# A change to a kernel

A Trainium2 kernel in Tile. Each change is traced through the code before it is run; then its result is given, and at the end why.

## The inputs

From the reference program:

~~~python
kernel_name = 'mk_xattn_ffn_d2_seqx_r4_1d46a8'
~~~

The reference program's inputs, by name, type and shape:

~~~text
x: float32 [2, 1024, 256]
ctx_1024: float32 [2, 77, 256]
fside_1x1xSxS2_0: float32 [1, 1, 1024, 77]
mask_BxSxS2_if1: int32 [2, 1024, 77]
L0_xattn_Wq: float32 [256, 256]
L0_xattn_Wk: float32 [256, 256]
L0_xattn_Wv: float32 [256, 256]
L0_xattn_Wo: float32 [256, 256]
L0_ffn_router_w: float32 [32, 256]
L0_ffn_router_bias: float32 [32]
L0_ffn_gate_w: float32 [32, 128, 256]
L0_ffn_up_w: float32 [32, 128, 256]
L0_ffn_down_w: float32 [32, 256, 128]
L0_ffn_sgate_w: float32 [512, 256]
L0_ffn_sup_w: float32 [512, 256]
L0_ffn_sdown_w: float32 [256, 512]
L1_xattn_Wq: float32 [256, 256]
L1_xattn_bq: float32 [256]
L1_xattn_Wk: float32 [256, 256]
L1_xattn_bk: float32 [256]
L1_xattn_Wv: float32 [256, 256]
L1_xattn_bv: float32 [256]
L1_xattn_Wo: float32 [256, 256]
L1_xattn_bo: float32 [256]
L1_ffn_gate_w: float32 [8, 256]
L1_ffn_gate_b: float32 [8]
L1_ffn_expert_bias: float32 [8]
L1_ffn_w1: float32 [8, 256, 1024]
L1_ffn_b1: float32 [8, 1024]
L1_ffn_w2: float32 [8, 1024, 256]
L1_ffn_b2: float32 [8, 256]
~~~

## The kernel

This version passes the check below. Parts that the changes do not touch are left out, as marked.

~~~python
from contextlib import ExitStack
import concourse.bass as bass
import concourse.bass_isa as bass_isa
import concourse.tile as tile
from concourse import mybir
from concourse.masks import make_identity
from concourse._compat import with_exitstack
F32 = mybir.dt.float32
I32 = mybir.dt.int32
BF16 = mybir.dt.bfloat16
F16 = mybir.dt.float16
AF = mybir.ActivationFunctionType
ALU = mybir.AluOpType
AX = mybir.AxisListType
PSUM = bass.MemoryType.PSUM
P = 128
D = 256
KC = D // P
B = 2
S = 1024
N = B * S
NT = N // P
TPB = S // P
NB = N // 512
H = 16
DH = D // H
HG = 8
NG = H // HG
SK = 77
RW = HG * SK
NV = (RW + P - 1) // P
E0, F0, HS0, TOPK = 32, 128, 512, 4
E1, F1 = 8, 1024
NS0 = N * TOPK // P + E0 - 1
NS1 = N // P + E1 - 1
NP = H // 2
KR = 3 * 2 * DH
VW = DH + 1
# ... lines 39 to 44 stand in the diff
EPS = 1e-5
class Step:
    def __init__(self, eng, cost, need=(), acq=(), rel=(), ev=(), lat=0.0, wait=True):
        self.eng, self.cost, self.lat, self.wait = eng, cost, lat, wait
        self.need, self.acq, self.rel, self.ev = need, acq, rel, ev
def _on(eng):
    return lambda cost, **k: Step(eng, cost, **k)
PE, ACT, DVE, POOL, SYNC = (_on(e) for e in ("pe", "act", "dve", "pool", "sync"))
HOP = 0.14
FAR = 1e9
class Plan:
    def __init__(self, caps, slack=0.0):
        self.slack = slack
        self.bufs = {k: [0.0] * n for k, n in caps.items()}
        self.events, self.free, self.chains = {}, {}, []
    def add(self, prio, gen, after=0.0):
        c = [prio, gen, after, None]
        self.advance(c)
        self.chains.append(c)
# ... lines 64 to 68 left out
    def start(self, c):
        st = c[3]
        t = max(c[2], self.free.get(st.eng, 0.0))
        for e in st.need:
# ... lines 73 to 76 left out
    def run(self):
        while True:
            self.chains = [c for c in self.chains if c[3] is not None]
            if not self.chains:
                return max(self.free.values())
            starts = [(self.start(c), c[0], n) for n, c in enumerate(self.chains)]
            first = {}
            for t, _, n in starts:
                e = self.chains[n][3].eng
                first[e] = min(t, first.get(e, FAR))
            best = {}
            for t, prio, n in starts:
                e = self.chains[n][3].eng
                if t <= first[e] + self.slack:
                    best[e] = min(best.get(e, (FAR, 0, 0.0)), (prio, n, t))
            t, n = min((b[2], b[1]) for b in best.values())
            c = self.chains[n]
            assert t < FAR, [(c[0], c[3].eng, c[3].need, c[3].acq) for c in self.chains]
            st = c[3]
            for b in st.acq:
                self.bufs[b].remove(min(self.bufs[b]))
            self.free[st.eng] = t + st.cost
            end = t + st.cost + st.lat + HOP
            for b in st.rel:
                self.bufs[b].append(end)
            for e in st.ev:
                self.events[e] = end
            c[2] = end if st.wait else t
            self.advance(c)
@with_exitstack
def tile_xattn_ffn(ctx: ExitStack, tc: tile.TileContext, t_in, out):
    nc = tc.nc
    const = ctx.enter_context(tc.tile_pool(name="const", bufs=1))
    small = ctx.enter_context(tc.tile_pool(name="small", bufs=4))
    dram = ctx.enter_context(tc.tile_pool(name="dram", bufs=1, space=bass.MemoryType.DRAM))
    hd = dram.tile([N, D + E0], F32, tag="hd", name="hd")
    hx = dram.tile([N, 2 * D], F32, tag="hx", name="hx")
    yd = dram.tile([NS0 * P, D], F32, tag="yd", name="yd")
    x = const.tile([P, NT, D], F32, tag="x", name="x")
    ctxT = const.tile([P, KC, B, SK], F32, tag="ctx", name="ctx")
    def load_x(t0, t1):
        nc.sync.dma_start(x[:, t0:t1, :], t_in["x"][:, t0:t1, :])
    ident = const.tile([P, P], F32, tag="ident", name="ident")
    make_identity(nc, ident)
    nhalf = const.tile([P, 8], F32, tag="nhalf", name="nhalf")
    nc.gpsimd.memset(nhalf, -0.5)
    hp = small.tile([P, 1], I32, tag="hp", name="hp", bufs=1)
    nc.gpsimd.iota(hp, pattern=[[0, 1]], base=0, channel_multiplier=1)
    nc.vector.tensor_scalar(hp, hp, 4, 1, ALU.arith_shift_right, ALU.bitwise_and)
    pmask = const.tile([P, 2], F32, tag="pmask", name="pmask")
    nc.vector.tensor_copy(pmask[:, 1:2], hp)
    nc.vector.tensor_scalar(pmask[:, 0:1], pmask[:, 1:2], -1.0, 1.0, ALU.mult, ALU.add)
    selk = const.tile([P, 4, 2, KR], F16, tag="selk", name="selk")
# ... lines 130 to 134 left out
    vm = const.tile([P, B * NG, VC // VW], F32, tag="vm", name="vm")
    selv = const.tile([SK, NV, P], F16, tag="selv", name="selv")
# ... lines 137 to 163 left out
        yield DVE(0.5, ev=["selv"])
# ... lines 165 to 207 left out
    def ln_begin(t0, nt):
        d = dict(t0=t0, nt=nt)
        for nm, sh in (("st", [P, nt, 6]), ("mv", [P, nt, 2]), ("v", [P, nt]), ("r0", [P, nt]), ("q", [P, nt])):
            d[nm] = small.tile(sh, F32, tag=f"ln{nm}{nt}", name="ln" + nm)
# ... lines 212 to 281 left out
        yield SYNC(0.1, lat=3.0)
# ... lines 283 to 296 left out
    def attn_prep(l, o, ap, wk, bank, tag, w, maski=None):
# ... lines 298 to 302 left out
        yield PE(2.1, acq=[tag])
# ... lines 304 to 338 left out
        yield ACT(0.5, ev=["sq"])
        k16 = wk.tile([P, 2, NG, B * SK], F16, tag="k16", name="k16", bufs=1)
        nc.scalar.activation(k16[:, 0], kT, AF.Copy, scale=sk)
        yield DVE(0.4, rel=[tag] if l == 0 else [])
# ... lines 343 to 363 left out
        yield PE(3.4, acq=[tag])
# ... lines 365 to 385 left out
        yield DVE(0.6, rel=[tag] if l == 0 else [])
# ... lines 387 to 411 left out
        yield ACT(0.6, ev=["wo"])
        nc.scalar.activation(w[:, 3], w[:, 3], AF.Copy, scale=iv)
    ATT_BUFS = dict(mm=2, sc=2, po=1, r=1, a=5, p16=3, pT=5, lnh=2, hT=2, q16=2, QS=2, oN=3, oT=3, route=2, rlnh=2, ln=4, ssg=2, h16=1)
    def attention(l, op, sli, pools, plan, add_y=None):
        work, ps_mm, ps_sc, ps_o, ps_r = pools
# ... lines 417 to 420 left out
        p16s = [work.tile([P, 2, NV * P], F16, tag=f"p16_{i}", name="p16", bufs=1) for i in range(3)]
        for p16 in p16s:
            nc.gpsimd.memset(p16[:, :, RW:], 0.0)
        turns = [0]
        def gathers(t):
            for k in range(TOPK):
                yield POOL(
                    1.04, need=[] if k else ["yd"], lat=1.8, ev=[("gx", t)] if k == TOPK - 1 else [],
                )
                nc.gpsimd.indirect_dma_start(
                    x[:, t, :], None, yd,
                    bass.IndirectOffsetOnAxis(ap=sli[:, t, k : k + 1], axis=0),
                    compute_op=ALU.add,
                )
        def block(m):
            t0 = BT * m
            for i in range(BT):
# ... lines 438 to 446 left out
                if i == 0:
                    d = ln_begin(t0, BT)
                ln_stats(d, i)
            yield from ln_roots(d)
            yield ACT(0.99, acq=["lnh"], rel=["ln"])
            h = work.tile([P, BT, D], F32, tag="lnh", name="lnh", bufs=2)
            for i in range(BT):
                ln_apply(d, i, h[:, i, :])
            yield PE(0.43, acq=["mm"], rel=["lnh"])
            pt = ps_mm.tile([P, BT, KC, P], F32, tag="mm", name="pt")
            for i in range(BT):
                for kc in range(KC):
                    nc.tensor.transpose(pt[:, i, kc, :], h[:, i, kc * P : (kc + 1) * P], ident)
            yield ACT(0.48, acq=["hT"], rel=["mm"])
            hT = work.tile([P, BT, KC, P], F32, tag="hT", name="hT", bufs=2)
            nc.scalar.copy(hT, pt)
            yield PE(1.92, acq=["mm"], rel=["hT"])
            pq = ps_mm.tile([P, NG, BW], F32, tag="mm", name="pq")
            for g in range(NG):
                for kc in range(KC):
                    nc.tensor.matmul(
                        pq[:, g, :].rearrange("p (i c) -> p i c", i=BT),
                        op["wq"][:, kc, g * P : (g + 1) * P], hT[:, :, kc, :],
# ... lines 470 to 476 left out
            yield ACT(0.57, need=["sq"], acq=["q16"])
            q16 = work.tile([P, 2, NG, BW], F16, tag="q16", name="q16", bufs=2)
            nc.scalar.activation(q16[:, 0], pq, AF.Copy, scale=op["sq"])
            yield DVE(0.66, rel=["mm"])
            nc.vector.scalar_tensor_tensor(q16[:, 1], pq, op["sq"], q16[:, 0], ALU.mult, ALU.subtract)
            c = slice(m * BW, (m + 1) * BW)
# ... lines 483 to 487 left out
            for i, hl in enumerate((0, 0, 1)):
# ... lines 489 to 491 left out
        def unit(t, g):
            u = t * NG + g
            m = t // BT
            yield PE(
                0.51, need=["KS0", "KS1", ("QS", m)] + ([("sc", u - 1)] if u else []), acq=["sc"],
                ev=[("sc", u)], rel=["QS"] if u % per == per - 1 else [],
            )
            KS, q = op["KS"], QS[m]
            sc = ps_sc.tile([P, HG, P], F32, tag="sc", name="sc")
            c = slice((t % BT) * P, (t % BT + 1) * P)
            for i in range(2):
                for j in range(2):
                    pr = 4 * g + 2 * i + j
                    nc.tensor.matmul(
                        sc[:, 2 * (2 * i + j) : 2 * (2 * i + j) + 2, :SK], q[:, pr, c],
# ... lines 507 to 509 left out
                if l == 1:
                    nc.tensor.matmul(
                        sc[:, 4 * i : 4 * i + 4, :SK], ident_b,
                        op["mask"][:, t : t + 1, :].to_broadcast([P, HG // 2, SK]),
                        start=False, stop=True,
                    )
            sck = sc[:, :, :SK]
            mx = small.tile([P, HG], F32, tag="mx", name="mx", bufs=8)
            mxb = mx[:, :, None].to_broadcast([P, HG, SK])
            if l == 0:
                yield DVE(0.71, acq=["a"], rel=["sc"])
                a = work.tile([P, HG, SK], F32, tag="a", name="a", bufs=5)
                nc.vector.scalar_tensor_tensor(
                    a, sck, op["beta"], op["bias"][:, t % TPB, None, :].to_broadcast([P, HG, SK]),
# ... lines 524 to 527 left out
                yield POOL(1.31)
                nc.gpsimd.tensor_tensor(a, a, mxb, ALU.subtract)
            else:
                yield DVE(0.71)
                nc.vector.tensor_reduce(mx, sck, AX.X, ALU.max)
                yield DVE(0.71, acq=["a"], rel=["sc"])
                a = work.tile([P, HG, SK], F32, tag="a", name="a", bufs=5)
                nc.vector.tensor_tensor(a, sck, mxb, ALU.subtract)
            yield ACT(0.7)
            nc.scalar.activation(a, a, AF.Exp, scale=1.0 if l == 0 else op["beta"])
            af = a.rearrange("p h k -> p (h k)")
            yield ACT(0.61, acq=["p16"])
# ... lines 540 to 547 stand in the diff
            yield PE(0.37, need=["VB"], acq=["po"], rel=["pT"])
            qi = (t // TPB) * NG + g
            VB = op["VB"]
            po = ps_o.tile([P, HG, VW], F32, tag="po", name="po")
            pf = po.rearrange("p h d -> p (h d)")
            order = [(j, 0, 0) for j in (0, 2, 4, 1, 3)]
            order += [(j, a, b) for j in range(NV) for a, b in ((0, 1), (1, 0))]
            for n, (j, a, b) in enumerate(order):
                r = min(P, RW - j * P)
# ... lines 557 to 565 left out
            yield DVE(
                0.2, acq=["oN"] if g == 0 else [], need=[("o", u - 1)] if g else [],
# ... lines 568 to 571 left out
            nc.vector.tensor_tensor(
                outs[t][:, g * P : (g + 1) * P].rearrange("p (h d) -> p h d", d=DH),
                po[:, :, :DH], rs[:, :, None].to_broadcast([P, HG, DH]), ALU.mult,
            )
        def output(t):
            yield PE(0.22, need=[("o", t * NG + g) for g in range(NG)], acq=["mm"], rel=["oN"])
            o = outs.pop(t)
            pt = ps_mm.tile([P, KC, P], F32, tag="mm", name="pt")
            for kc in range(KC):
                nc.tensor.transpose(pt[:, kc, :], o[:, kc * P : (kc + 1) * P], ident)
            yield ACT(0.27, acq=["oT"], rel=["mm"])
            oT = work.tile([P, KC, P], F32, tag="oT", name="oT")
            nc.scalar.copy(oT, pt)
            yield PE(1.4, need=["wo"], acq=["mm"], rel=["oT"])
            pw = ps_mm.tile([P, D], F32, tag="mm", name="pw")
            for kc in range(KC):
                nc.tensor.matmul(
                    pw, oT[:, kc, :], op["wo"][:, kc, :], start=(kc == 0), stop=False
                )
            if l == 1:
                nc.tensor.matmul(pw, ones_b[:, :P], op["bo3"], start=False, stop=False)
# ... lines 593 to 608 stand in the diff
        yield PE(0.3, acq=[tag], need=["consts"] + ([("ms", g - 1)] if g else []))
        R = ps.tile([P, nt, ne], F32, tag="mm", name="R")
        mms = [(0, ustr, mk)]
        for t in range(nt - 1):
            mms.append((
                t + 1, ones_b[:, :P],
                mask[:, t0 + t : t0 + t + 1, :].to_broadcast([P, nt - 1 - t, ne]),
            ))
        for q in range(g):
            mms.append((0, ones_b[:, :P], k["msum"][:, q, None, :].to_broadcast([P, nt, ne])))
        for n, (t, a, b) in enumerate(mms):
            nc.tensor.matmul(R[:, t:, :], a, b, start=(n == 0), stop=(n == len(mms) - 1))
        big = 0.17 if kk > 1 else 0.1
        yield DVE(big, ev=[("ms", g)])
        with nc.allow_low_precision(reason="integers up to 16"):
# ... lines 624 to 626 left out
        yield DVE(big, rel=[tag])
# ... lines 628 to 630 left out
        m = work.tile([P, nt, 8], F32, tag=f"mr{ne}", name="mr", bufs=2)
        if kk > 1:
            V = work.tile([P, nt, ne], F32, tag=f"Vr{ne}", name="Vr", bufs=2)
            nc.vector.tensor_tensor(V, mk, ebase[:, None, :].to_broadcast([P, nt, ne]), ALU.mult)
# ... lines 635 to 643 left out
        pi = work.tile([P, nt, kk], I32, tag=f"pi{ne}", name="pi", bufs=2)
# ... lines 645 to 647 left out
        yield DVE(0.08, ev=[("pf", g)])
        pf = work.tile([P, nt * kk], F16, tag=f"pf{ne}", name="pf", bufs=2)
        nc.vector.tensor_copy(pf, pi.rearrange("p t k -> p (t k)"))
        k["pf"][g] = pf
    def home(k, t0, nt, m, work):
        ts = slice(t0, t0 + nt)
# ... lines 654 to 656 left out
        nc.vector.tensor_tensor(e, mk, rev[:, None, :].to_broadcast([P, nt, E1]), ALU.mult)
# ... lines 658 to 661 left out
        j = work.tile([P, nt], I32, tag="hmj", name="hmj", bufs=2)
# ... lines 663 to 671 left out
        nc.vector.scalar_tensor_tensor(q, j, float(E1 - 1), r, ALU.add, ALU.subtract)
        yield DVE(0.08)
        nc.vector.tensor_tensor(q, q, k["go"][:, ts], ALU.mult)
        yield DVE(0.08, ev=[("at", t0)])
        nc.vector.tensor_tensor(k["at"][:, ts], q, r, ALU.add)
    def places(k, g, t0, nt):
# ... lines 678 to 681 left out
        yield DVE(size, need=[("pf", g), "consts"])
        nc.vector.tensor_tensor(
            oa, iota_e[:, :, : nt * kk], pf[g][:, None, :].to_broadcast(sh), ALU.is_equal
        )
        yield DVE(size, ev=[("oa", g)], rel=["route"])
# ... lines 687 to 691 left out
        nc.vector.tensor_tensor(oa, oa, tk[:, None, :].to_broadcast(sh), ALU.mult)
    def slots(k, ng, work, ps, tag):
        ne, kk, ns, mask = k["ne"], k["kk"], k["ns"], k["mask"]
        yield PE(0.3, acq=[tag])
        cnt = ps.tile([ne, P], F32, tag="mm", name="cnt")
# ... lines 697 to 700 left out
        yield DVE(0.2, rel=[tag])
        ci = work.tile([ne, P], I32, tag=f"ci{ne}", name="ci", bufs=1)
# ... lines 703 to 709 left out
        cb = work.tile([ne, P], BF16, tag=f"cb{ne}", name="cb", bufs=1)
        nc.vector.tensor_copy(cb, ci)
        yield PE(0.3, acq=[tag])
        po = ps.tile([P, 2, ne], F32, tag="mm", name="po")
        nc.tensor.matmul(po, cb, uu[:ne, :, :ne], start=True, stop=True)
        yield DVE(0.15, rel=[tag])
        off = work.tile([P, 2, ne], F32, tag=f"off{ne}", name="off", bufs=1)
        if kk > 1:
            nc.vector.tensor_copy(off, po)
# ... lines 719 to 724 stand in the diff
        ce = work.tile([P, ne], F32, tag=f"ce{ne}", name="ce", bufs=1)
        nc.vector.tensor_scalar(ce, off[:, 1, :], iota_p, None, ALU.is_le)
        es_ = work.tile([P, 1], F32, tag=f"es{ne}", name="es", bufs=1)
        V = work.tile([P, NT, ne], F16 if kk > 1 else F32, tag=f"V{ne}", name="V", bufs=1)
        ob_ = off[:, 0:1, :].to_broadcast([P, NT, ne])
# ... lines 730 to 739 left out
        nc.vector.tensor_scalar(es_, es_, float(ne - 1), None, ALU.min)
        yield PE(0.3, acq=[tag], ev=["pe"], wait=False)
        pe = ps.tile([1, P], F32, tag="mm", name="pe")
        nc.tensor.matmul(pe, es_, ident, start=True, stop=True)
        sf = work.tile([P, NT * kk], F16, tag=f"sf{ne}", name="sf", bufs=1)
        if kk > 1:
# ... lines 746 to 752 left out
            si = work.tile([P, NT, kk], I32, tag=f"si{ne}", name="si", bufs=1)
# ... lines 754 to 756 left out
        else:
            yield DVE(0.08)
            nc.vector.tensor_tensor(m[:, :, 1], m[:, :, 0], k["go"], ALU.mult)
            yield DVE(0.08, need=[("at", RUNS[-1][0])])
            nc.vector.tensor_tensor(sf, m[:, :, 1], k["at"], ALU.add)
        yield DVE(0.2, need=["pe"], rel=[tag], wait=False)
        nc.vector.tensor_copy(k["ei"], pe)
        parts = [
            (g, i, min(8, nt * kk)) for g, (_, nt) in enumerate(RUNS) for i in range(0, nt * kk, 8)
        ]
        for q, (g, i0, n) in enumerate(parts):
            yield DVE(ns * n * 0.00055, acq=["ob"])
            ob = k["pool"].tile([P, 2, D], F32, tag="lnh", name="ob", bufs=2)
            ob = ob.rearrange("p a d -> p (a d)").bitcast(F16)[:, : ns * n]
            ob = ob.rearrange("p (s n) -> p s n", n=n)
            c0 = RUNS[g][0] * kk + i0
            nc.vector.tensor_tensor(
                ob, iota_e[:, :ns, :n], sf[:, None, c0 : c0 + n].to_broadcast([P, ns, n]),
# ... lines 775 to 777 left out
            yield PE(0.06 * n, need=[("oa", g)], acq=[] if q else [tag], rel=["ob"], wait=last)
            if q == 0:
                mp = ps.tile([P, ns], F32, tag="mm", name="mp")
# ... lines 781 to 785 left out
        yield DVE(0.17, rel=[tag])
# ... lines 787 to 789 left out
    def slot_tiles(pool, ne, kk, ns):
        k = dict(ne=ne, kk=kk, ns=ns, pf={}, pool=pool)
        if kk > 1:
            k["sli"] = const.tile([P, NT, kk], I32, tag=f"sli{ne}", name="sli")
        else:
            k["go"] = pool.tile([P, NT], F32, tag="go", name="go")
            k["at"] = pool.tile([P, NT], F32, tag="at", name="at")
# ... lines 797 to 802 stand in the diff
        k["oa"] = [
            pool.tile([P, P, nt * kk], F16, tag=f"oa{ne}_{g}", name="oa")
            for g, (_, nt) in enumerate(RUNS)
        ]
        return k
    def shared_weights(o, wk, wsh, wr):
# ... lines 809 to 816 left out
        yield POOL(0.5)
        nc.gpsimd.partition_all_reduce(m[:, 1, :], m[:, 0, :], P, bass_isa.ReduceOp.absmax)
        sc, inv = yield from pow2(m[:, 1, :], pers, "wss", 2.0 ** -60)
# ... lines 820 to 824 left out
        sh, ih = yield from pow2(gu, pers, "shs", 2.0 ** -60)
# ... lines 826 to 832 left out
        yield DVE(0.3, ev=["wr"])
# ... lines 834 to 837 left out
        nc.vector.tensor_scalar(rf[0], wr, sc[:, 3:4], None, ALU.mult)
        nc.vector.scalar_tensor_tensor(rf[1], wr, sc[:, 3:4], rf[0], ALU.mult, ALU.subtract)
        for i in range(3):
            for c in (slice(0, 512), slice(512, 1024)):
                yield ACT(0.6)
                nc.scalar.activation(wsh[:, i, c], wsh[:, i, c], AF.Copy, scale=sc[:, i : i + 1])
                yield ACT(0.5)
                nc.scalar.copy(w16[:, 0, i, c], wsh[:, i, c])
                yield POOL(1.1, ev=["w16"] if i == 2 and c.start else [])
                nc.gpsimd.tensor_tensor(
                    w16[:, 1, i, c], wsh[:, i, c], w16[:, 0, i, c], ALU.subtract
                )
    HL = ((0, 0), (0, 1), (1, 0))
    def turned(h, ps):
        pt = ps.tile([P, 2, D], F32, tag="mm", name="pt")
# ... lines 853 to 858 left out
    def ln_steps(t0, nt):
        for i in range(nt):
            yield DVE(0.34, need=[("x", t0 + i)], acq=[] if i else ["route"])
# ... lines 862 to 864 left out
        yield from ln_roots(d)
        return d
    def route0(k, t0, nt, hT, work, ps, tag, late):
        o, sc, G, m8, mask = k["sw"], k["sc"], k["G"], k["m8"], k["mask"]
        d = yield from ln_steps(t0, nt)
        for i in range(0, nt, 2):
# ... lines 871 to 876 left out
            yield PE(0.43, acq=[tag], rel=["rlnh"])
            pt = turned(h, ps)
            yield ACT(0.57)
            hi = hT[:, i : i + 2, 0].rearrange("p i c n -> p i (c n)")
            nc.scalar.activation(hi, pt, AF.Copy, scale=2.0 ** 11)
            yield DVE(0.66, rel=[tag], ev=[("hT", t0 // 4)] if i + 2 == nt else [])
            nc.vector.scalar_tensor_tensor(
                hT[:, i : i + 2, 1].rearrange("p i c n -> p i (c n)"), pt, 2.0 ** 11, hi,
                ALU.mult, ALU.subtract,
            )
        yield PE(0.7, need=["wr"], acq=[tag])
        pl = ps.tile([P, nt, E0], F32, tag="mm", name="pl")
        for i in range(nt):
            for n, (a, b) in enumerate(HL):
                for kc in range(KC):
                    nc.tensor.matmul(
                        pl[:, i, :], hT[:, i, a, kc, :], o["wr"][:, b, kc, :],
# ... lines 894 to 896 left out
        ts = slice(t0, t0 + nt)
        yield DVE(0.26, rel=[tag])
        s = work.tile(sh, F32, tag="rs", name="rs", bufs=2)
        nc.vector.scalar_tensor_tensor(
            s, pl, o["il"], o["rb"][:, None, :].to_broadcast(sh), ALU.mult, ALU.add
# ... lines 902 to 906 left out
        nc.vector.tensor_tensor(s, s, m[:, :, None].to_broadcast(sh), ALU.subtract)
# ... lines 908 to 915 left out
        p = sc[:, ts, :E0]
        nc.vector.tensor_tensor(p, s, sm[:, :, None].to_broadcast(sh), ALU.mult)
        yield DVE(0.1 * nt)
        mx = work.tile([P, nt, 8], F32, tag="mx8", name="mx8", bufs=2)
        for i in range(nt):
            nc.vector.max(mx[:, i, :], sc[:, t0 + i, :E0])
# ... lines 922 to 925 left out
        for i in range(nt):
            nc.vector.match_replace(left[:, i, :], m8[:, t0 + i, :], sc[:, t0 + i, :], -8.0)
        yield DVE(0.14)
        nc.vector.tensor_scalar(mask[:, ts, :], left[:, :, :E0], -7.0, None, ALU.is_lt)
    def gates0(k, g, t0, nt):
        ts = slice(t0, t0 + nt)
        yield DVE(0.09, need=[("ms", g)])
# ... lines 933 to 939 left out
        nc.vector.tensor_tensor(
            k["G"][:, ts, :], k["sc"][:, ts, :E0], sm[:, :, None].to_broadcast([P, nt, E0]), ALU.mult
# ... lines 942 to 944 left out
    NHC = HS0 // P
    def shared_products(o, hT, i, c, dst):
        for q, (a, b) in enumerate(HL):
            for kc in range(KC):
                nc.tensor.matmul(
                    dst.rearrange("p (t n) -> p t n", t=4),
                    o["w"][:, b, i, kc * HS0 + c * P : kc * HS0 + (c + 1) * P],
                    hT[:, :, a, kc, :],
                    start=(q == 0 and kc == 0), stop=(q == 2 and kc == KC - 1),
# ... lines 954 to 962 stand in the diff
    def shared_rest(o, hT, sg, wk, ps, tag, bank, done, nm):
        ups = {}
        def hidden(c, pg, g):
            if pg is not None:
                yield ACT(0.6, rel=[bank], acq=["ssg"])
                g = wk.tile([P, 512], F32, tag="ssg", name="ssg", bufs=2)
                nc.scalar.activation(g, pg, AF.Silu, scale=o["ig"])
            yield DVE(0.66, need=[("up", nm, c)], rel=[bank])
            nc.vector.scalar_tensor_tensor(g, ups.pop(c), o["cu"], g, ALU.mult, ALU.mult)
            yield ACT(0.52)
            nc.scalar.copy(h16[:, 0, c, :], g)
            yield DVE(0.6, rel=["ssg"] if pg is not None else [], ev=[("h", nm, c)])
            nc.vector.tensor_tensor(h16[:, 1, c, :], g, h16[:, 0, c, :], ALU.subtract)
        for c in range(NHC):
            pg = None
            if sg is None:
                yield PE(1.28, acq=[bank], need=[("hT", nm), "w16"])
                pg = ps.tile([P, 512], F32, tag=tag, name="pg")
                shared_products(o, hT, 0, c, pg)
            yield hidden(c, pg, None if sg is None else sg[:, c, :])
            yield PE(
                1.28, acq=[bank] if c else [bank, "h16"], need=[] if sg is None else [nm],
                ev=[("up", nm, c)],
            )
            ups[c] = ps.tile([P, 512], F32, tag=tag, name="pu")
# ... lines 988 to 1008 stand in the diff
            t = slice(t0 + i, t0 + i + 2)
            nc.vector.scalar_tensor_tensor(
# ... lines 1011 to 1016 stand in the diff
        ps_u = es.enter_context(tc.tile_pool(name="f0_u", bufs=2, space=PSUM))
        ps_e = es.enter_context(tc.tile_pool(name="f0_e", bufs=1, space=PSUM))
        ps_o = es.enter_context(tc.tile_pool(name="f0_o", bufs=2, space=PSUM))
        st = {}
        def take(s):
            hs = work.tile([P, D + E0], F32, tag="hs", name="hs", bufs=7)
            nc.gpsimd.indirect_dma_start(
                hs, None, hd, bass.IndirectOffsetOnAxis(ap=k["gi"][:, s : s + 1], axis=0),
            )
            st[s] = dict(h=hs)
        def turn(s):
            pt = ps_t.tile([P, KC, P], F32, tag="pt", name="pt")
            for kc in range(KC):
                nc.tensor.transpose(pt[:, kc, :], st[s]["h"][:, kc * P : (kc + 1) * P], ident)
            hT = work.tile([P, KC, P], F32, tag="hsT", name="hsT")
            nc.vector.tensor_copy(hT, pt)
            st[s]["hT"] = hT
        def up(s):
            e = regs[s]
            pu = ps_u.tile([P, 2, F0], F32, tag="pu", name="pu")
            for kc in range(KC):
                nc.tensor.matmul(
                    pu, st[s]["hT"][:, kc, :], w0[:, bass.ds(e, 1), kc * D : (kc + 1) * D],
                    start=(kc == 0), stop=(kc == KC - 1),
                )
            sg = work.tile([P, F0], F32, tag="sg", name="sg")
            nc.scalar.activation(sg, pu[:, 0, :], AF.Silu)
            he = work.tile([P, F0], F32, tag="he", name="he")
            nc.vector.tensor_tensor(he, sg, pu[:, 1, :], ALU.mult)
            st[s]["he"] = he
        def mid(s):
            pt = ps_e.tile([P, P], F32, tag="pe", name="pe")
            nc.tensor.transpose(pt, st[s]["he"], ident)
            heT = work.tile([P, P], F32, tag="heT", name="heT")
            nc.vector.tensor_copy(heT, pt)
            st[s]["heT"] = heT
        def down(s):
            e = regs[s]
            po = ps_o.tile([P, D], F32, tag="po", name="po")
            nc.tensor.matmul(
                po, st[s]["heT"], w0[:, bass.ds(e, 1), 2 * D : 3 * D], start=True, stop=True
            )
            y = work.tile([P, D], F32, tag="y", name="y")
            gate = st[s]["h"][:, D:][:, bass.ds(regs_a[s], 1)]
            nc.scalar.activation(y, po, AF.Copy, scale=gate)
            nc.sync.dma_start(yd[s * P : (s + 1) * P, :], y)
# ... lines 1063 to 1070 stand in the diff
                    skip_runtime_bounds_check_because="a count of at most 31 experts",
# ... lines 1072 to 1095 stand in the diff
        nc.sync.dma_start(rows_of(hx[:, D:], t0, nt), x[:, t0 : t0 + nt, :])
        hT = work.tile([P, nt, D], F32, tag="hTr", name="hTr", bufs=2)
        for i in range(0, nt, 2):
            yield (DVE if late else ACT)(0.65 if late else 0.99, acq=["rlnh"])
            h = work.tile([P, 2, D], F32, tag="lnh", name="lnh", bufs=2)
# ... lines 1101 to 1104 left out
            yield PE(0.43, acq=[tag], rel=["rlnh"])
            pt = turned(h, ps)
            yield ACT(0.48, rel=[tag])
            nc.scalar.copy(hT[:, i : i + 2, :], pt)
        yield PE(0.22 * nt * KC, acq=[tag])
        pl = ps.tile([P, nt, E1], F32, tag="mm", name="pl")
        for i in range(nt):
            for kc in range(KC):
                nc.tensor.matmul(
                    pl[:, i, :], hT[:, i, kc * P : (kc + 1) * P], wr1[:, kc, :],
# ... lines 1115 to 1117 left out
        yield DVE(0.1, rel=[tag])
        s = work.tile([P, nt, E1], F32, tag="gl", name="gl", bufs=2)
        nc.vector.tensor_tensor(s, pl, gb1[:, None, :].to_broadcast([P, nt, E1]), ALU.add)
        yield DVE(0.1)
        nc.vector.tensor_tensor(s, s, eb1[:, None, :].to_broadcast(sh), ALU.add)
# ... lines 1123 to 1126 left out
        nc.vector.tensor_tensor(s, s, m[:, :, None].to_broadcast(sh), ALU.is_equal)
        yield DVE(0.1)
        nc.vector.tensor_tensor(s, s, rev[:, None, :].to_broadcast(sh), ALU.mult)
# ... lines 1130 to 1133 left out
        nc.vector.tensor_tensor(
            k["mask"][:, t0 : t0 + nt, :], s, cm[:, :, None].to_broadcast(sh), ALU.is_equal
        )
    def experts1(k, pools, es):
        nf = F1 // P
        st, ev = {}, {}
        def weights(s):
            wp = pools[s % WB]
            w = wp.tile([P, 2 * 2048 + nf], F32, tag="w1", name="w1")
            b2 = wp.tile([P, D], F32, tag="b2", name="b2")
# ... lines 1144 to 1150 stand in the diff
            nc.sync.dma_start(b2, b2s.partition_broadcast(P))
        def take(s):
            hs = work.tile([P, 2 * D], F32, tag="hs", name="hs", bufs=5)
            nc.gpsimd.indirect_dma_start(
                hs, None, hx, bass.IndirectOffsetOnAxis(ap=k["gi"][:, s : s + 1], axis=0),
            )
            st.setdefault(s, {})["h"] = hs
        def turn(s):
            u = st[s]
            pt = ps_t.tile([P, KC, P], F32, tag="pt", name="pt")
            for kc in range(KC):
                nc.tensor.transpose(pt[:, kc, :], u["h"][:, kc * P : (kc + 1) * P], ident)
            hT = work.tile([P, KC, P], F32, tag="hsT", name="hsT")
            nc.vector.tensor_copy(hT, pt)
            xb = work.tile([P, D], F32, tag="xb", name="xb")
            nc.gpsimd.tensor_tensor(xb, u["h"][:, D:], u["b2"], ALU.add)
            u.update(xb=xb, hT=hT)
        def up(s):
            u = st[s]
            w, hT = u["w"], u["hT"]
            h1 = work.tile([P, nf, P], F32, tag="h1", name="h1")
            for f in range(nf):
                ph = ps_h.tile([P, P], F32, tag="ph", name="ph")
                for kc in range(KC):
                    nc.tensor.matmul(
                        ph, w[:, kc * F1 + f * P : kc * F1 + (f + 1) * P], hT[:, kc, :],
                        start=(kc == 0), stop=(kc == KC - 1),
                    )
                b = w[:, 2048 + f : 2049 + f]
                if f % 2:
                    nc.vector.tensor_scalar(h1[:, f, :], ph, b, 0.0, ALU.add, ALU.max)
                else:
                    nc.scalar.activation(h1[:, f, :], ph, AF.Relu, bias=b)
            u["h1"] = h1
        def down(s):
            u = st.pop(s)
            po = ps_o.tile([P, D], F32, tag="po", name="po")
            for f in range(nf):
                nc.tensor.matmul(
                    po, u["h1"][:, f, :], u["w"][:, 2048 + nf + f * D : 2048 + nf + (f + 1) * D],
                    start=(f == 0), stop=(f == nf - 1),
                )
            y = work.tile([P, D], F32, tag="y", name="y")
            nc.vector.tensor_tensor(y, po, u["xb"], ALU.add)
            nc.gpsimd.indirect_dma_start(
                out, bass.IndirectOffsetOnAxis(ap=k["so"][:, s : s + 1], axis=0), y, None,
                bounds_check=N - 1, oob_is_err=False,
            )
        for s in range(WB):
            yield from weights(s)
            yield
        work = es.enter_context(tc.tile_pool(name="f1s", bufs=2))
# ... lines 1203 to 1205 left out
        for s in range(3):
            take(s)
        r = nc.values_load_multi_w_load_instructions(
            k["ei"][0:1, E1:NS1], min_val=0, max_val=E1 - 1, engines=[mybir.EngineType.SP],
            skip_runtime_bounds_check_because="a count of at most 7 experts",
        )[1]
        ev.update({E1 + i: r[i] for i in range(NS1 - E1)})
        so = const.tile([P, NS1], F32, tag="sof", name="sof")
        nc.vector.tensor_scalar(so, k["tok"], 0.0, float(N + 1), ALU.is_equal, ALU.mult)
# ... lines 1215 to 1233 stand in the diff
            es.enter_context(tc.tile_pool(name=f"at{l}_mm", bufs=2, space=PSUM)),
            es.enter_context(tc.tile_pool(name=f"at{l}_sc", bufs=2, space=PSUM)),
            es.enter_context(tc.tile_pool(name=f"at{l}_o", bufs=1, space=PSUM)),
            es.enter_context(tc.tile_pool(name=f"at{l}_r", bufs=1, space=PSUM)),
        )
    def chain(*gens):
        for g in gens:
            yield from g
    ctx.enter_context(tc.manual_schedule())
    pers = ctx.enter_context(tc.tile_pool(name="pers", bufs=1))
    hTb = pers.tile([P, NT - 4 * NSD, 2, KC, P], F16, tag="hTb", name="hTb")
    es_d, es_w = ExitStack(), ExitStack()
    dp = es_d.enter_context(tc.tile_pool(name="dsp", bufs=1))
    k0 = slot_tiles(dp, E0, TOPK, NS0)
    k0["sc"] = dp.tile([P, NT, E0 + 4], F32, tag="sc", name="sc")
    k0["m8"] = dp.tile([P, NT, 8], F32, tag="m8r", name="m8r")
    for i in range(4):
        nc.gpsimd.memset(k0["sc"][:, :, E0 + i : E0 + i + 1], -2.0 - i)
        nc.gpsimd.memset(k0["m8"][:, :, 4 + i : 5 + i], -2.0 - i)
    k0["G"] = dp.tile([P, NT, E0], F32, tag="G", name="G")
    hTa = dp.tile([P, 4 * NSD, 2, KC, P], F16, tag="hTa", name="hTa")
    def hTs(t0, nt):
        if t0 < 4 * NSD:
            return hTa[:, t0 : t0 + nt]
        return hTb[:, t0 - 4 * NSD : t0 - 4 * NSD + nt]
    with ExitStack() as es:
        ap = es.enter_context(tc.tile_pool(name="at0c", bufs=1))
        pools = attn_pools(es, 0)
        w = ap.tile([P, 4, KC, D], F32, tag="w_att", name="w_att0")
        wl = lambda q, c: q.dma_start(w[:, c], t_in["attn_w0"][:, c])
        load_x(0, BT)
# ... lines 1265 to 1268 left out
        load_x(BT, 2 * BT)
        fside = ap.tile([P, TPB, SK], F32, tag="fside", name="fside")
        nc.scalar.dma_start(fside, t_in["fside"])
        load_x(2 * BT, 4 * BT)
        wl(nc.scalar, 3)
        load_x(4 * BT, NT)
# ... lines 1275 to 1280 left out
        bq = load([P, NG], t_in["bqr"], "bq")
        bk = load([P, NG], t_in["bkr"], "bk")
# ... lines 1283 to 1287 left out
        plan = Plan(ATT_BUFS)
        for m in range(NT // BT):
            plan.events["xin", m] = 3.0 + 1.5 * m
        def bank(shape):
            t = pools[2].tile([P, HG, P], F32, tag="sc", name="prep")
# ... lines 1293 to 1299 left out
        plan.add(-30, attn_prep(0, op0, ap, ap, bank, "sc", w), 5.2)
        plan.add(-25, value_constants())
        plan.add(-25, attn_prep_v(0, op0, ap, ap, bank, "sc", w), 7.0)
# ... lines 1303 to 1305 left out
        plan.add(18, shared_rest(sw, hTs(0, 4), None, ap, pools[4], "mm", "r", add_x(0, "r"), 0))
        plan.add(20, chain(three_rows(t_in["bq"], ap, "bq3", op1), three_rows(t_in["bo"], ap, "bo3", op1)), 30.0)
        attention(0, op0, None, pools, plan)
        for g, (t0, nt) in enumerate(RUNS[:-1]):
            plan.add(7 * g + 10, chain(
                route0(k0, t0, nt, hTs(t0, nt), dp, pools[4], "r", False),
                rank(k0, g, t0, nt, dp, pools[4], "r"), gates0(k0, g, t0, nt),
# ... lines 1313 to 1315 left out
        plan.run()
    w0p = es_w.enter_context(tc.tile_pool(name="f0w", bufs=1, side="right"))
    w0 = w0p.tile([P, E0, 3 * D], F32, tag="w0", name="w0")
    def load_w0(first):
        for q in range(first, 16, 2):
            e = slice(2 * q, 2 * q + 2)
            yield ACT(0.1, lat=4.2)
            nc.scalar.dma_start(w0[:, e, :], t_in["w_exp0"][:, e, :])
    with ExitStack() as es:
        wk = es.enter_context(tc.tile_pool(name="sh", bufs=1))
        ps = es.enter_context(tc.tile_pool(name="d_mm", bufs=3, space=PSUM))
        pss = es.enter_context(tc.tile_pool(name="d_s", bufs=4, space=PSUM))
        plan = Plan(dict(mm=3, s=4, ob=2, ssg=2, h16=1, route=2, rlnh=2))
# ... lines 1329 to 1338 left out
        plan.add(0, chain(
            route0(k0, t0, nt, hTs(t0, nt), dp, ps, "mm", True),
            rank(k0, g, t0, nt, dp, ps, "mm"), slots(k0, len(RUNS), wk, ps, "mm"),
# ... lines 1342 to 1347 left out
        for n in range(1, NSD):
            plan.events["hT", n] = 0.0
# ... lines 1350 to 1352 left out
        plan.run()
    es_d.close()
    with ExitStack() as es:
        ap = es.enter_context(tc.tile_pool(name="at1c", bufs=1))
        w = ap.tile([P, 4, KC, D], F32, tag="w_att", name="w_att1")
        with ExitStack() as e2:
            wk = e2.enter_context(tc.tile_pool(name="ap1", bufs=1))
            ps = e2.enter_context(tc.tile_pool(name="ap1_ps", bufs=1, space=PSUM))
            maski = wk.tile([P, NT, SK], I32, tag="maski", name="maski")
            def bank(shape):
                return ps.tile(shape, F32, tag="mm", name="prep")
            prep = chain(
                attn_prep(1, op1, ap, wk, bank, "mm", w, maski),
                attn_prep_v(1, op1, ap, wk, bank, "mm", w),
# ... lines 1367 to 1375 left out
        dp = es_w.enter_context(tc.tile_pool(name="f1d", bufs=1, side="right"))
        k1 = slot_tiles(dp, E1, 1, NS1)
# ... lines 1378 to 1380 left out
        with ExitStack() as e2:
            wk = e2.enter_context(tc.tile_pool(name="sh1", bufs=1))
            pools = attn_pools(e2, 1)
            sg = [wk.tile([P, NHC, 512], F32, tag=f"sg{n}", name="sg") for n in range(NB - NSD)]
            ysh = {}
            def keep_y(n):
                def done(i, py):
                    yield ACT(0.57, acq=[] if i else ["ysh"], rel=["r"], ev=[("y", n)] if i else [])
                    if i == 0:
                        ysh[n] = wk.tile([P, 4, D], F32, tag="ysh", name="ysh", bufs=3)
                    nc.scalar.activation(ysh[n][:, i : i + 2, :], py, AF.Copy, scale=k0["sw"]["iy"])
                return done
            def add_y(t):
                nc.vector.tensor_tensor(x[:, t, :], x[:, t, :], ysh[t // 4][:, t % 4, :], ALU.add)
            plan = Plan(dict(ATT_BUFS, ysh=3, h16=1))
            def first_weights(n):
# ... lines 1397 to 1416 stand in the diff
            plan.run()
    for i in range(1, WB):
        wps.append(es_f.enter_context(tc.tile_pool(name=f"f1w{i}", bufs=1)))
    with ExitStack() as e2:
        ps = e2.enter_context(tc.tile_pool(name="g_mm", bufs=4, space=PSUM))
        g = len(RUNS) - 1
        t0, nt = RUNS[g]
        plan = Plan(dict(mm=4, ob=2, route=1, rlnh=2))
        for e in ["consts", ("ms", g - 1)] + [("x", t) for t in range(NT)] + [("oa", i) for i in range(g)]:
            plan.events[e] = 0.0
        plan.add(0, chain(
            route1(k1, t0, nt, dp, ps, "mm", True), rank(k1, g, t0, nt, dp, ps, "mm"),
# ... lines 1429 to 1435 stand in the diff
    es_f.close()
    es_w.close()
def _layout(i):
    import numpy as np
    i = {k: np.asarray(v) for k, v in i.items()}
# ... lines 1441 to 1458 left out
    gu = np.stack([experts_in(i[f"L0_ffn_{c}_w"]).reshape(P, E0, KC, F0) for c in ("gate", "up")], axis=3)
# ... lines 1460 to 1463 left out
    a["bqr"] = i["L1_xattn_bq"].reshape(NG, P).T
    a["bkr"] = i["L1_xattn_bk"].reshape(NG, P).T
# ... lines 1466 to 1471 left out
    w1 = i["L1_ffn_w1"].reshape(E1, KC, P, F1).transpose(2, 0, 1, 3).reshape(P, E1, 2048)
# ... lines 1473 to 1477 left out
def kernel(**inputs):
    import concourse.bacc as _bacc
    import concourse.tile as _tile
    from concourse import mybir as _mybir
    from concourse.bass_utils import run_bass_kernel_spmd as _run
# ... lines 1483 to 1494 left out
~~~

## The check

Each version is built for the chip and then run in the instruction-level simulator with its race detector on. The run must end, and the outputs must be finite and agree with the reference within bounds. A version can fail by a data race, a semaphore race, a deadlock, NaN or inf, wrong values, a read of memory that it has not written, or a refusal by the build. The simulator fills memory that was never written with NaN and refuses most reads of bytes that still belong to an earlier tile. Tile gives a tile its slot at its first write; tiles of one tag take their slots in the order in which the code first writes them, while other ready work may be reordered; a deadlock over slots is found when the kernel is built. The race detector takes semaphore waits and drains, with what follows from them, as order. Queue order serves between TensorE's matmuls and transposes, except in the row-tile case below; on another engine it does not order a compute instruction's write after an earlier compute instruction's read, whatever the distance. It also counts as data races, when nothing orders them, two engines on one PSUM bank and 32-partition quadrant, reads included; two matmuls from different row tiles of one tiling mode into one bank and quadrant; and two Pool instructions in which different Q7 cores both read or both write the same 16 partitions, the cores being counted from each operand's start partition. A wait on an engine's compute instruction covers its earlier compute instructions. Most reads of SBUF or PSUM bytes last written under another tensor's name are refused, padding included.

## Change 1, to the kernel above

~~~diff
--- before.py
+++ after.py
@@ -39,6 +39,7 @@
 VSEG = [(0, 3, 0), (1, 3, 3 * VW), (3, 3, 6 * VW), (4, 3, 9 * VW), (6, 2, 12 * VW)]
 VC = 14 * VW
 RUNS = [(0, 4), (4, 4), (8, 4), (12, 4)]
+NU0, NU1 = 60, 12
 NSD = 2
 WB = 3
 BT = 2
@@ -540,8 +541,11 @@
             p16 = p16s[turns[0] % 3]
             turns[0] += 1
             nc.scalar.copy(p16[:, 0, :RW], af)
-            yield POOL(1.31, rel=["a"])
-            nc.gpsimd.tensor_tensor(p16[:, 1, :RW], af, p16[:, 0, :RW], ALU.subtract)
+            dve = l == 1 and u % 4 == 0
+            yield DVE(0.71, rel=["a"]) if dve else POOL(1.31, rel=["a"])
+            (nc.vector if dve else nc.gpsimd).tensor_tensor(
+                p16[:, 1, :RW], af, p16[:, 0, :RW], ALU.subtract
+            )
             yield SYNC(0.1, lat=2.6, acq=["pT"], rel=["p16"])
             pT = work.tile([P, 2 * NV, P], F16, tag="pT", name="pT", bufs=5)
             nc.sync.dma_start_transpose(pT, p16.rearrange("p a c -> p (a c)"))
@@ -593,16 +597,16 @@
             nc.tensor.matmul(pw, ident, x[:, t, :], start=False, stop=True)
             yield ACT(0.27, rel=["mm"], ev=[("x", t)])
             nc.scalar.copy(x[:, t, :], pw)
-        ahead = 8
+        ahead = 12 if l else 8
         if l == 1:
             for t in range(NT):
-                plan.add(NG * (t - t % BT) - ahead - 4, gathers(t))
+                plan.add(NG * (t - t % BT) - ahead, gathers(t))
         for m in range(NT // BT):
             plan.add(per * m - ahead, block(m))
         for t in range(NT):
             for g in range(NG):
                 plan.add(t * NG + g, unit(t, g))
-            plan.add(t * NG + (6 if l == 0 else 3), output(t))
+            plan.add(t * NG + (6 if l == 0 else 2), output(t))
     def rank(k, g, t0, nt, work, ps, tag):
         ne, kk, mask = k["ne"], k["kk"], k["mask"]
         mk = mask[:, t0 : t0 + nt, :]
@@ -719,6 +723,8 @@
         else:
             nc.vector.tensor_copy(off[:, 0, :], po[:, 0, :])
             nc.vector.tensor_scalar(off[:, 1, :], po[:, 1, :], float(ne), None, ALU.add)
+        yield DVE(0.07)
+        nc.vector.tensor_copy(k["nu"], off[0:1, 1, ne - 1 : ne])
         Vm = k["Vm"]
         m = work.tile([P, NT, 8], F32, tag=f"m8{ne}", name="m8", bufs=1)
         yield DVE(0.75 if kk > 1 else 0.3)
@@ -797,6 +803,7 @@
         k["tok"] = const.tile([P, ns], F32, tag=f"tok{ne}", name="tok")
         k["gi"] = const.tile([P, ns], I32, tag=f"gi{ne}", name="gi")
         k["ei"] = const.tile([1, P], I32, tag=f"ei{ne}", name="ei")
+        k["nu"] = const.tile([1, 1], I32, tag=f"nu{ne}", name="nu")
         k["mask"] = pool.tile([P, NT, ne], BF16, tag=f"mask{ne}", name="mask")
         k["msum"] = pool.tile([P, len(RUNS), ne], BF16, tag=f"msum{ne}", name="msum")
         k["Vm"] = pool.tile([P, NT, ne], F32, tag=f"Vm{ne}", name="Vm")
@@ -954,9 +961,10 @@
                 )
     def shared_gate(o, hT, sg, ps, tag, nm):
         for c in range(0, NHC, 2):
-            yield PE(2.56, acq=[tag])
-            pg = ps.tile([P, 2, 512], F32, tag=tag, name="pg")
             for a in range(2):
+                yield PE(1.28, acq=[] if a else [tag])
+                if a == 0:
+                    pg = ps.tile([P, 2, 512], F32, tag=tag, name="pg")
                 shared_products(o, hT, 0, c + a, pg[:, a, :])
             yield ACT(1.0, rel=[tag], ev=[nm] if c + 2 == NHC else [])
             nc.scalar.activation(sg[:, c : c + 2, :], pg, AF.Silu, scale=o["ig"])
@@ -988,21 +996,23 @@
             shared_products(o, hT, 1, c, ups[c])
             if c == 0:
                 h16 = wk.tile([P, 2, NHC, 512], F16, tag="h16", name="h16", bufs=1)
-        for i in range(0, 4, 2):
+        for i in range(4):
             yield PE(
-                2.6, need=[("h", nm, c) for c in range(NHC)], acq=[bank],
-                rel=["h16"] if i else [],
-            )
-            py = ps.tile([P, 2, D], F32, tag=tag, name="py")
-            for a in range(2):
-                for q, (u, v) in enumerate(HL):
-                    for c in range(NHC):
-                        nc.tensor.matmul(
-                            py[:, a, :], h16[:, u, c, (i + a) * P : (i + a + 1) * P],
-                            o["w"][:, v, 2, c * D : (c + 1) * D],
-                            start=(q == 0 and c == 0), stop=(q == 2 and c == NHC - 1),
-                        )
-            yield from done(i, py)
+                1.3, need=[] if i else [("h", nm, c) for c in range(NHC)], acq=[] if i % 2 else [bank],
+                rel=["h16"] if i == 3 else [],
+            )
+            if i % 2 == 0:
+                py = ps.tile([P, 2, D], F32, tag=tag, name="py")
+            for q, (u, v) in enumerate(HL):
+                for c in range(NHC):
+                    nc.tensor.matmul(
+                        py[:, i % 2, :], h16[:, u, c, i * P : (i + 1) * P],
+                        o["w"][:, v, 2, c * D : (c + 1) * D],
+                        start=(q == 0 and c == 0), stop=(q == 2 and c == NHC - 1),
+                    )
+            if i % 2 == 0:
+                continue
+            yield from done(i - 1, py)
     def add_x(t0, bank):
         def done(i, py):
             yield DVE(0.66, rel=[bank])
@@ -1011,6 +1021,10 @@
                 x[:, t, :], py, k0["sw"]["iy"], x[:, t, :], ALU.mult, ALU.add
             )
         return done
+    def slots_used(k, ns):
+        return nc.values_load_multi_w_load_instructions(
+            k["nu"], min_val=0, max_val=ns, skip_runtime_bounds_check_because="a count of slots",
+        )[1][0]
     def experts0(k, w0, es, hook):
         work = es.enter_context(tc.tile_pool(name="f0s", bufs=3))
         ps_t = es.enter_context(tc.tile_pool(name="f0_t", bufs=2, space=PSUM))
@@ -1063,8 +1077,8 @@
             del st[s]
         regs, regs_a = {}, {}
         RB = 8
-        def get_regs(s):
-            n = min(RB, NS0 - s)
+        def get_regs(s, end):
+            n = min(RB, end - s)
             for r, e in ((regs, mybir.EngineType.PE), (regs_a, mybir.EngineType.Activation)):
                 v = nc.values_load_multi_w_load_instructions(
                     k["ei"][0:1, s : s + n], min_val=0, max_val=E0 - 1, engines=[e],
@@ -1072,24 +1086,34 @@
                 )[1]
                 for i in range(n):
                     r[s + i] = v[i]
-        for s in range(4):
-            take(s)
-        get_regs(0)
-        turn(0)
-        for s in range(NS0 + 2):
-            if s % RB == RB // 2 and s + RB // 2 < NS0:
-                get_regs(s + RB // 2)
-            if s + 4 < NS0:
-                take(s + 4)
-            if s + 1 < NS0:
-                turn(s + 1)
-            if s < NS0:
-                up(s)
-            hook(s)
-            if 0 <= s - 1 < NS0:
-                mid(s - 1)
-            if 0 <= s - 2 < NS0:
-                down(s - 2)
+        def run(first, end, hook):
+            for s in range(first, first + 4):
+                take(s)
+            get_regs(first, end)
+            turn(first)
+            for s in range(first, end + 2):
+                if (s - first) % RB == RB // 2 and s + RB // 2 < end:
+                    get_regs(s + RB // 2, end)
+                if s + 4 < end:
+                    take(s + 4)
+                if s + 1 < end:
+                    turn(s + 1)
+                if s < end:
+                    up(s)
+                hook(s)
+                if first <= s - 1 < end:
+                    mid(s - 1)
+                if first <= s - 2 < end:
+                    down(s - 2)
+        zero = work.tile([P, D], F32, tag="zero", name="zero", bufs=1)
+        nc.gpsimd.memset(zero, 0.0)
+        nc.sync.dma_start(
+            yd[NU0 * P :, :].rearrange("(s p) d -> p s d", p=P),
+            zero[:, None, :].to_broadcast([P, NS0 - NU0, D]),
+        )
+        run(0, NU0, hook)
+        with tc.If(slots_used(k, NS0) > NU0):
+            run(NU0, NS0, lambda s: None)
     def route1(k, t0, nt, work, ps, tag, late):
         d = yield from ln_steps(t0, nt)
         yield SYNC(0.1, wait=False)
@@ -1144,7 +1168,7 @@
             st.setdefault(s, {}).update(w=w, b2=b2)
             e = s if s < E1 else ev[s]
             src, n = t_in["w_exp1"], 2048 + nf
-            for c in (slice(0, n), slice(n, n + 2048)):
+            for c in (slice(0, 1024), slice(1024, n), slice(n, n + 1024), slice(n + 1024, n + 2048)):
                 nc.sync.dma_start(w[:, c], src[:, e, c] if s < E1 else src[:, bass.ds(e, 1), c])
                 yield
             b2s = t_in["b2"][s : s + 1, :] if s < E1 else t_in["b2"][bass.ds(e, 1), :]
@@ -1215,19 +1239,28 @@
         nc.vector.tensor_tensor(so, so, k["tok"], ALU.add)
         k["so"] = const.tile([P, NS1], I32, tag="soi", name="soi")
         nc.vector.tensor_scalar(k["so"], so, -1.0, None, ALU.add)
-        turn(0)
-        for s in range(NS1 + 1):
-            if s + 3 < NS1:
-                take(s + 3)
-            if s < NS1:
-                up(s)
-            if s + 1 < NS1:
-                turn(s + 1)
-            if s >= 1:
-                down(s - 1)
-                if s - 1 + WB < NS1:
-                    for _ in weights(s - 1 + WB):
-                        pass
+        def run(first, end):
+            turn(first)
+            for s in range(first, end + 1):
+                if s + 3 < end:
+                    take(s + 3)
+                if s < end:
+                    up(s)
+                if s + 1 < end:
+                    turn(s + 1)
+                if s > first:
+                    down(s - 1)
+                    if s - 1 + WB < end:
+                        for _ in weights(s - 1 + WB):
+                            pass
+        run(0, NU1)
+        with tc.If(slots_used(k, NS1) > NU1):
+            for s in range(NU1, NS1):
+                for _ in weights(s):
+                    pass
+            for s in range(NU1, min(NU1 + 3, NS1)):
+                take(s)
+            run(NU1, NS1)
     def attn_pools(es, l):
         return (
             es.enter_context(tc.tile_pool(name=f"at{l}", bufs=3)),
@@ -1397,20 +1430,20 @@
                 for _ in range(n):
                     yield SYNC(0.1, lat=3.0)
                     next(slots1)
-            plan.add(200, first_weights(3), 60.0)
+            plan.add(200, first_weights(5), 35.0)
             for e in ("KS0", "KS1", "VB", "sq", "wo", "consts"):
                 plan.events[e] = 0.0
             plan.events["yd"] = 3.0
             attention(1, op1, k0["sli"], pools, plan, add_y)
             for n in range(NSD, NB):
                 o, hT = k0["sw"], hTs(4 * n, 4)
-                plan.add(-40 + n, shared_gate(o, hT, sg[n - NSD], pools[2], "sc", ("sg", n)))
+                plan.add(-10 + n, shared_gate(o, hT, sg[n - NSD], pools[2], "sc", ("sg", n)))
                 plan.add(
-                    8 * n - 14,
+                    16 * (n - 2) - 2,
                     shared_rest(o, hT, sg[n - NSD], wk, pools[4], "mm", "r", keep_y(n), ("sg", n)),
                 )
             for g, (t0, nt) in enumerate(RUNS[:-1]):
-                plan.add(8 * g + 10, chain(
+                plan.add(7 * g + 6, chain(
                     route1(k1, t0, nt, dp, pools[4], "r", False),
                     rank(k1, g, t0, nt, dp, pools[4], "r"), places(k1, g, t0, nt),
                 ))
@@ -1429,7 +1462,7 @@
             slots(k1, len(RUNS), dp, ps, "mm"),
         ))
         plan.add(1, places(k1, g, t0, nt))
-        plan.add(2, first_weights(3 * (WB - 1)))
+        plan.add(2, first_weights(5 * (WB - 1)))
         plan.run()
     for _ in slots1:
         pass
~~~

### Trace

1. Hunks in order.
 - NU0, NU1 = 60, 12 are new constants.
 - Unit softmax: the low half `p16[:, 1, :RW]` goes to VectorE when `l == 1 and u % 4 == 0`.
 - Attention: priorities and `ahead` change.
 - slots: a new DVE copy into `k["nu"]`; slot_tiles adds the `nu` tile, [1,1] I32, in const.
 - shared_gate: one PE step becomes two; the PSUM tag is unchanged.
 - shared_rest: the `py` loop splits into four PE steps.
 - `slots_used` reads `nu` into registers.
 - experts0: the loop becomes `run(first, end, hook)`, with a zero tile, a zero DMA into `yd`, and a second run under `tc.If`.
 - weights: 2 column DMAs become 4.
 - experts1: the loop becomes `run(first, end)`, with a tail under `tc.If` that preloads weights and hs tiles.
 - first_weights counts go 3 to 5; plan priorities change.

2. Unit hunk. `yield DVE(0.71, rel=["a"]) if dve else POOL(...)` parses as a yield of the conditional. Inputs `af` (F32) and `p16[:, 0]` (F16) and the output are all SBUF starting at partition 0, so this is legal on VectorE, and the two inputs share a quadrant. `u` is set at the head of unit. The write precedes the transposing DMA of p16 in code. No fault.

3. shared_gate. At a=0 the step acquires the tag and creates `pg`; at a=1 nothing is acquired and the same `pg` is written in its second bank (512 fp32 each). The release stays on the ACT step after both. Closed.

4. shared_rest. For i = 0, 1, 2, 3: i=0 creates py and acquires; i=1 writes `py[:, 1, :]` from h16 columns 128..255, then calls `done(0, py)`; i=2 and 3 do the same and call `done(2, py)`. The old calls were done(0) and done(2). Column (i+a)*P equals the new i*P. `continue` at even i skips done. h16 is released at i=3, the last reader. Closed.

5. nu. `off[0:1, 1, ne-1:ne]` is F32, written just before by VectorE and copied to I32. For kk=4 it is the second half of `po`; for kk=1 it has `float(ne)` added. Under the reading that it is the inclusive slot end of the last expert, what values arise? Layer 0: 2048*4/128 = 64 full slots at least, so nu >= 64. Layer 1: 2048/128 = 16, so nu >= 16. NS0 = 64+31 = 95; NS1 = 16+7 = 23. Both conditions, `> 60` and `> 12`, therefore hold on any input: both tails always run.

6. weights yields. Four chunk yields plus the outer `yield` per slot give 5, matching `first_weights(5)` and `5 * (WB - 1)`. The chunks 0..1024, 1024..2056, 2056..3080, 3080..4104 cover 2*2048+8 = 4104 columns without a gap.

7. experts0 main run, first=0, end=60. take(0..3), get_regs(0) for 0..7; s=4 gets 8..15; s=52 gets 56..59. take(s+4) stops at 59. Live hs at iteration s are s-2..s+4, 7 tiles, equal to bufs=7. The hook now runs 62 times, not 97; whether its caller drains the rest is in omitted lines.

8. experts0 tail, first=60, end=95. get_regs(60) covers 60..67, s=64 gets 68..75, and so on to 95. Seven hs tiles live again. The zero DMA writes yd rows 7680 on, [128, 35, 256]; the y DMAs of slots 60..94 overwrite them later. Could the zero land last? It is write-after-write on a Tile DRAM tile, whose dependencies are tracked, so the later DMA gets a wait. Closed.

9. experts1 main run, first=0, end=12. take(0..2) came earlier; take(s+3) goes up to 11. weights(s-1+3) after down(s-1): down(8) brings weights(11). down(9), (10), (11) bring none. Slot 11's tile sits in wps[2] until down(11). This holds.

10. experts1 tail. `for s in range(NU1, NS1): for _ in weights(s): pass` is range(12, 23): eleven slots, each taking `w1` and `b2` from `pools[s % WB]` with WB = 3. How many slots has each pool? The printed pool creation for i = 1, 2 has bufs=1; the creation of the first is not printed. So pool 0 gets 12, 15, 18, 21; pool 1 gets 13, 16, 19, 22; pool 2 gets 14, 17, 20. Before the first up there are three or four tiles for each pool.

11. Trace pool 1. w(13) is written, taking the only slot. w(16) is next written under the same tag, still inside the preload loop. It needs w(13) released. w(13)'s readers are `up(13)` and `down(13)`, inside `run(NU1, NS1)`, which comes after the whole preload in code. Its release depends on all its accessors, so it cannot precede down(13). The first write of w(16) therefore stands in code ahead of every instruction that would free its slot.

12. Could other ready work pass it? The data path alone lets PE do down(13) while SP stalls: w(13), w(14), takes and turns need nothing from a later SP instruction. So a freely reordering scheduler might squeeze through. But `ctx.enter_context(tc.manual_schedule())` covers this code, and the kernel's whole Plan class, with its `acq`/`rel` accounting, exists to emit instructions in an order in which each slot is free by the time its tile is written. Under an order kept as written, w(16) waits for readers that stand later in code.

13. Does the loop also repeat loads? After down(12), run calls weights(15) again, then weights(16) after down(13). The second tile replaces the first in `st`, before turn(15) at s=14, so values would be right if it ever ran. The preload beyond slot 14 is pure excess, fitting only when NS1 - NU1 <= WB; here 23 - 12 = 11 > 3.

14. Weighing. Everything but the layer-1 tail closes. The preload of eleven weight tiles into three one-slot pools comes ahead of all readers, on every schedule that follows code order, and is met when the kernel is built, before any data value matters. The forecast is a deadlock over the `w1` and `b2` slots, with the remaining doubt being a scheduler that lets later engines' work pass the stalled DMA.

Verdict before the run: it deadlocks (chance of passing: 14 in 100).

### Result

The version deadlocked.

~~~text
DeadlockException: Deadlock detected!
Tile w1_9272 (needed by I-9274, InstDMACopy from kernel.py::1172) is waiting for a slot of tag 'w1' (without tag= or offset=, a tile's tag is its name) of pool 'f1w2' (bufs=1); all of that tag's slots are held by w1_9251.
If the tiles on a line above must be live at the same time, raise bufs= for their tag or give some of them another tag.
  line 1524, in kernel: with _tile.TileContext(nc) as tc:
~~~

## Trying a fix

Steps 10 and 11 name the fault for another pool: the message's `f1w2`, `bufs=1`, would be slots 14, 17 and 20, so `w1_9272` and its holder `w1_9251` are likely two of them, three `weights` calls apart. The preload must stop after `WB` slots; `run` loads the others.

~~~diff
--- before.py
+++ after.py
@@ -1256,5 +1256,5 @@
         run(0, NU1)
         with tc.If(slots_used(k, NS1) > NU1):
-            for s in range(NU1, NS1):
+            for s in range(NU1, min(NU1 + WB, NS1)):
                 for _ in weights(s):
                     pass
~~~

The preload now brings slots 12, 13 and 14, one for each pool, after the last uses of slots 9, 10 and 11. Inside `run`, `weights(15)` follows `down(12)`, and so on to slot 22, each loaded once. At most five `hs` tiles are needed. What remains is whatever the build error hid: the two `tc.If` blocks, the hook called 62 times and the new `nu` reads. Chance of passing: 72 in 100.

The patched version passed the check.

The pass bears out the preload as the fault and shows none behind it; on a chip the patched version was not run. The patch cures the fault for the check. It gives up the early loads of slots 15 to 22, which `run` already issued again after each `down`. More `bufs` for the weight pools would be another place, if space allows. The `nu` reads and both `tc.If` blocks passed with the rest, but no run tested them alone.

## Why change 1 failed

Tile's slot rule decides the case: a one-slot tag takes a new tile only after the old tile's readers. Before the change, each load past the first `WB` slots stood after `down(s - 1)`, the last reader of its pool's tile.

What the trace leaves open is why the build stops at this pool. In code `down(14)` also follows `up(15)`, which reads the tile that `run` loads again after the whole preload. The matmuls of `down(12)` and `down(13)` need no such load, since the `b2` of `turn(15)` is added on another engine, so slots 15 and 16 could still get their places while slot 17 could not, if remainder 2 is that pool.

On a chip. The build stops while the instructions are being ordered, so no program exists and nothing reaches a chip.

The trace in hindsight. The forecast was right, by the right cause; steps 10 and 11 decided it. One clause of step 12 is too wide: "takes and turns need nothing from a later SP instruction" fails for `turn(15)`, which stands before `down(13)` and adds the `b2` that `run` loads again after the preload. Step 11 followed pool 1; the count holds there too, but slot 16 probably did get its place. Step 13's "fitting only when NS1 - NU1 <= WB" is then too strict as well. Step 12's doubt, that a scheduler "might squeeze through", is settled only under this kernel's `tc.manual_schedule()`: it did not get through the whole preload. The trace did not join step 13's second load of slot 15 to `up(15)`, which stands ahead of `down(14)`.

Step 5's slot totals rest on a guess that the copied offset is inclusive, and step 7 on an unseen caller for the hook, so step 14's "Everything but the layer-1 tail closes" is wider than the printed lines support, although the patched version passed with those parts in place. Step 14's "three one-slot pools" includes a first pool whose creation is not printed.

To carry over. When a change moves weight loads ahead of the loop that uses them, count the tiles of each tag that each pool receives before the first reader in code, and compare that with the tag's `bufs`. Where the count is larger, ask whether the readers of the old tile can run without anything that is queued behind the waiting load.
